# A change to a kernel

A Trainium2 kernel in Tile. Each change is traced through the code before it is run; then its result is given, and at the end why.

## The inputs

From the reference program:

~~~python
kernel_name = 'mk_cond_resid_d2_seqx_r2_4a87ed'
_drawn_inputs = setup_inputs
def setup_inputs(seed: int=0):
    np.random.seed(seed)
    _w = jnp.asarray
    def _rec_inputs():
        import jax
        import jax.numpy as jnp
        _rk = jax.random.key(seed)
        x = -0.000125 + 0.9999 * jax.random.normal(jax.random.fold_in(_rk, 1), (4, 1024, 512), jnp.float32)
        _lenS = 1024 - jax.random.randint(jax.random.fold_in(_rk, 7), (4,), 0, max(1, 1024 // 4) + 1, jnp.int32)
        _lenS2 = 1024 - jax.random.randint(jax.random.fold_in(_rk, 8), (4,), 0, max(1, 1024 // 4) + 1, jnp.int32)
        cond_1024 = 0.00513981 + 1.0024 * jax.random.normal(jax.random.fold_in(_rk, 11), (4, 512), jnp.float32)
        return (x, cond_1024)
    x, cond_1024 = _rec_inputs()
    def _L0_cond_setup():
        import jax, jax.numpy as jnp
        import numpy as np
        IN_FEATURES = 512
        OUT_FEATURES = 512
        BATCH = 32
        SEQ = 512
        EPS = 1e-08
        key = jax.random.key(seed)
        k1, k2, k3 = jax.random.split(key, 3)
        Efou = jax.random.normal(k1, (BATCH, SEQ, IN_FEATURES), dtype=jnp.float32)
        y = jax.random.normal(k2, (BATCH, IN_FEATURES), dtype=jnp.float32)
        weight = jax.random.normal(k3, (IN_FEATURES, OUT_FEATURES), dtype=jnp.float32)
        return {'Efou': Efou, 'y': y, 'weight': weight}
    _L0_cond_all = _L0_cond_setup()
    _L0_cond_in = {k: v for k, v in _L0_cond_all.items() if k in ('weight',)}
    del _L0_cond_all
    def _L1_cond_setup():
        import jax, jax.numpy as jnp
        import numpy as np
        D, HS, HE, E, K = (512, 1024, 512, 8, 2)
        B, T = (4, 512)
        N_SHARED = 1
        key = jax.random.key(seed)
        ks = jax.random.split(key, 9)
        g = lambda k, shape, s: jax.random.normal(k, shape, jnp.float32) * s
        return {'x': g(ks[0], (B, T, D), 1.0), 't_emb': g(ks[1], (B, D), 1.0), 'router_W': g(ks[2], (2 * D, E), 0.01), 'router_bias': jnp.zeros((E,), jnp.float32), 'w1': g(ks[3], (D, HS), 0.02), 'w3': g(ks[4], (D, HS), 0.02), 'w2': g(ks[5], (HS, D), 0.02), 'W1e': g(ks[6], (E, D, HE), 0.02), 'W2e': g(ks[7], (E, HE, D), 0.02)}
    _L1_cond_all = _L1_cond_setup()
    _L1_cond_in = {k: v for k, v in _L1_cond_all.items() if k in ('router_W', 'router_bias', 'w1', 'w3', 'w2', 'W1e', 'W2e')}
    del _L1_cond_all
    return {'x': x, 'cond_1024': cond_1024, 'L0_cond_weight': _L0_cond_in['weight'], 'L1_cond_router_W': _L1_cond_in['router_W'], 'L1_cond_router_bias': _L1_cond_in['router_bias'], 'L1_cond_w1': _L1_cond_in['w1'], 'L1_cond_w3': _L1_cond_in['w3'], 'L1_cond_w2': _L1_cond_in['w2'], 'L1_cond_W1e': _L1_cond_in['W1e'], 'L1_cond_W2e': _L1_cond_in['W2e']}
def setup_inputs(seed=0):
    import zlib
    import numpy as np
    out = dict(_drawn_inputs(seed))
    spreads = {'L1_cond_router_bias': (0.0, 0.769)}
    factors = {'L1_cond_router_W': 19.985}
    for name, (base, spread) in spreads.items():
        noise = np.random.default_rng([zlib.crc32(name.encode()), seed]).standard_normal(out[name].shape)
        drawn = base * np.exp(spread * noise) if base else spread * noise
        out[name] = jnp.asarray(drawn.astype(out[name].dtype))
    for name, factor in factors.items():
        out[name] = (out[name] * factor).astype(out[name].dtype)
    return out
~~~

## The kernel

This version passes the check below. Parts that the changes do not touch are left out, as marked.

~~~python
import math
from contextlib import ExitStack
import concourse.bass as bass
import concourse.tile as tile
from concourse import mybir
from concourse._compat import with_exitstack
from concourse.bass import ds, ts
FP = mybir.dt.float32
I32 = mybir.dt.int32
U32 = mybir.dt.uint32
AF = mybir.ActivationFunctionType
ALU = mybir.AluOpType
AX = mybir.AxisListType
P = 128
Q = 32
TB = 512
GS = 256
EPS = 1e-8
DENOM_MIN = 1e-9
LOWEST = -3.0e38
TAIL = 2
WARM = 5
@with_exitstack
def kernel_body(
# ... lines 25 to 33 left out
    w2: bass.AP,
    w1e: bass.AP,
    w2e: bass.AP,
    out: bass.AP,
):
    nc = tc.nc
    B, S, D = x.shape
    HS = w1.shape[1]
    E, _, HE = w1e.shape
    N = B * S
    KC = D // P
    NB = N // TB
    NS = TB // P
    NT = N // P
    BPB = S // TB
    HSC = HS // P
    HC = HE // P
    SUB = GS // P
    SEGS = GS // Q
    SURE = 2 * N // GS
    NSLOT = SURE + E - 1
    ROWS = NSLOT * GS
    LINES = ROWS // Q
# ... lines 57 to 62 left out
    const = ctx.enter_context(tc.tile_pool(name="const", bufs=1))
    big_pool = ctx.enter_context(tc.tile_pool(name="big", bufs=1))
    keep = ctx.enter_context(tc.tile_pool(name="keep", bufs=1))
    shw = ctx.enter_context(tc.tile_pool(name="shw", bufs=1))
    dram = ctx.enter_context(tc.tile_pool(name="dram", bufs=1, space=bass.MemoryType.DRAM))
    ps_a = ctx.enter_context(tc.tile_pool(name="ps_a", bufs=4, space=bass.MemoryType.PSUM))
    ps_b = ctx.enter_context(tc.tile_pool(name="ps_b", bufs=1, space=bass.MemoryType.PSUM))
    def bank_a(name):
        return ps_a.tile([P, TB], FP, tag="a", name=name)
    turns = []
    def bank_b(name, n=None):
        if n is None:
            n = len(turns) % 4
            turns.append(name)
        return ps_b.tile([P, TB], FP, tag=f"b{n}", name=name)
    x1_d = dram.tile([N, D], FP, name="x1_d")
    ys_d = dram.tile([ROWS, D], FP, name="ys_d")
    base_d = dram.tile([early * TB, D], FP, name="base_d")
    w1e_d = dram.tile([E * P, KC * HE], FP, name="w1e_d")
    tok_d = dram.tile([ROWS, 1], I32, name="tok_d")
    x1_segs = x1_d.rearrange("n (g c) -> (n g) c", c=P)
    def rows_to_features(eng, tile_ap, dram_2d):
        v = dram_2d.rearrange("(g k j) o -> g j k o", g=KC, k=KC, j=Q)
        for g in range(KC):
            eng.dma_start(out=tile_ap[ts(g, Q)], in_=v[g])
    def load_segments(eng, tile_ap, dram_rows):
        v = dram_rows.rearrange("(q i) (g c) -> g i q c", i=Q, c=P)
        for g in range(KC):
            eng.dma_start(out=tile_ap[ts(g, Q)], in_=v[g])
    def store_segments(eng, dram_rows, tile_ap):
        v = dram_rows.rearrange("(q i) (g c) -> g i q c", i=Q, c=P)
        for g in range(KC):
            eng.dma_start(out=v[g], in_=tile_ap[ts(g, Q)])
    big = [big_pool.tile([P, KC, TB], FP, name=f"big{i}") for i in range(early)]
    PAIRS = early // 2
    idx = [const.tile([P, NT], I32, name=f"idx{i}") for i in range(2)]
    gate = [const.tile([P, NT], FP, name=f"gate{i}") for i in range(2)]
    addr = [const.tile([P, NT], I32, name=f"addr{i}") for i in range(2)]
    owner = const.tile([1, NSLOT], I32, name="owner")
    spare = const.tile([1, 1], I32, name="spare")
    toks = const.tile([P, LINES], I32, name="toks")
    toks_raw = const.tile([P, LINES], I32, name="toks_raw")
    bias_sb = const.tile([P, E], FP, name="bias_sb")
    score = const.tile([P, NT, E], FP, name="score")
    dmod = const.tile([P, KC * B], FP, name="dmod")
    t_logit = const.tile([P, B, E], FP, name="t_logit")
    w13 = [shw.tile([P, KC, HS], FP, name=f"w{i}_sb") for i in (1, 3)]
    w2_sb = shw.tile([P, HSC, D], FP, name="w2_sb")
    SEG = TB // Q * P
    seg3 = shw.tile([P, 3 * SEG], FP, name="seg3")
    w0t = shw.tile([P, KC * D], FP, name="w0t")
    x1T6 = keep.tile([P, KC, TB], FP, name="x1T6")
    zeros = w0t[:, 3 * KC // 2 * TB // 2 :]
    lin_ctx = ctx.enter_context(ExitStack())
    lin0 = lin_ctx.enter_context(tc.tile_pool(name="lin0", bufs=1))
    late2 = lin_ctx.enter_context(tc.tile_pool(name="late2", bufs=2))
    lin = lin_ctx.enter_context(tc.tile_pool(name="lin", bufs=2))
    cond_sb = late2.tile([B, D], FP, tag="partial", name="cond_sb")
    cond_p = late2.tile([B, KC, P], FP, tag="partial", name="cond_p")
    w0sq = lin0.tile([P, KC, KC, P], FP, tag="w0sq", name="w0sq")
    ident4 = lin0.tile([B, B], FP, name="ident4")
    w0_sb = w0t.rearrange("p (k d) -> p k d", k=KC)
    condT = lin0.tile([P, KC, B], FP, name="condT")
    ysT = lin0.tile([P, KC, B], FP, name="ysT")
    ys2 = lin0.tile([P, KC, Q], FP, name="ys2")
    var = lin0.tile([P, KC * B], FP, name="var")
    newt = lin0.tile([P, KC * B], FP, name="newt")
    prod = lin0.tile([P, KC, B, E], FP, name="prod")
    rw_sb = lin0.tile([P, KC, E], FP, name="rw_sb")
    rw_pad = lin0.tile([P, KC, Q], FP, name="rw_pad")
    fold = lin0.tile([P, E], FP, name="fold")
    segs, xTs, x1T = {}, {}, {}
    HALF = TB // 2
    HU, KH, TH = HSC // 2, KC // 2, TB // 2
    def new_seg(blk):
        segs[blk] = seg3[:, ts((blk + 1) % 3, SEG)].rearrange("p (q c) -> p q c", c=P)
    def load_segments_part(eng, blk, lo, n, g):
        v = x_f[ds(blk * TB + lo, n)].rearrange("(q i) (g c) -> g i q c", i=Q, c=P)
        eng.dma_start(out=segs[blk][ts(g, Q), ds(lo // Q, n // Q)], in_=v[g])
    def load_x(eng, blk):
        new_seg(blk)
        for g in range(KC):
            load_segments_part(eng, blk, 0, TB, g)
    def load_w0(eng, g, lo, hi):
        v = w0.rearrange("(g k j) o -> g j k o", g=KC, k=KC)
        eng.dma_start(out=w0_sb[ts(g, Q), lo:hi, :], in_=v[g][:, lo:hi, :])
    nc.sync.dma_start(out=cond_sb, in_=cond)
    new_seg(0)
    for g in range(KC):
        load_w0(nc.sync, g, 0, 1)
    for g in range(KC):
        load_segments_part(nc.scalar, 0, 0, HALF, g)
    for g in range(KC):
        load_w0(nc.sync, g, 1, KC)
    idle = x1T6[:, 0, :]
    nc.vector.memset(idle, 0.0)
    pz = bank_b("pz")
    for _ in range(WARM // 2):
        nc.tensor.matmul(pz, lhsT=idle[:, :P], rhs=idle, start=True, stop=True)
    nc.scalar.activation(newt, idle[:, : KC * B], AF.Square)
    nc.gpsimd.memset(ident4, 0.0)
# ... lines 164 to 166 left out
    ones = const.tile([P, 2 * P], FP, name="ones")
    nc.gpsimd.memset(ones, 1.0)
    nc.gpsimd.memset(fold, 0.0)
    for k in range(KC):
# ... lines 171 to 178 left out
        )
    rows_to_features(nc.gpsimd, rw_sb, router_w[ds(D, D)])
    nc.gpsimd.memset(rw_pad, 0.0)
    rows_to_features(nc.gpsimd, rw_pad[:, :, :E], router_w[:D])
# ... lines 183 to 195 left out
    before = const.tile([P, P], FP, name="before")
# ... lines 197 to 200 left out
    falling = const.tile([P, NT, E], FP, name="falling")
    for e in range(E):
        nc.gpsimd.memset(falling[:, :, e : e + 1], float(E - e))
    steps = const.tile([P, NSLOT], FP, name="steps")
    nc.gpsimd.iota(steps, pattern=[[1, NSLOT]], base=0, channel_multiplier=0, allow_small_or_imprecise_dtypes=True)
    token = const.tile([P, NT], I32, name="token")
    nc.gpsimd.iota(token, pattern=[[P, NT]], base=0, channel_multiplier=1)
    part = const.tile([P, 1], FP, name="part")
# ... lines 209 to 212 left out
    def by_chunk(ap):
        return ap.rearrange("p (g k j) -> p k g j", g=KC, k=KC)
    def new_wm(b):
        return lin.tile([P, KC, KC, P], FP, tag="wm", name=f"wm{b}")
    def modulate(wm, b, k):
        nc.vector.tensor_scalar(
            wm[:, k].rearrange("p k (g j) -> p k g j", g=KC),
            by_chunk(w0_sb[:, k, :]),
            ysT[:, k, b : b + 1],
            None,
            ALU.mult,
        )
    def new_xT(blk):
        xTs[blk] = lin.tile([P, KC, TB], FP, tag="xT", name=f"xT{blk}")
    def turn_x(blk, k, lo=0, n=TB):
        nc.vector.transpose(xTs[blk][:, k, ds(lo, n)], segs[blk][:, ds(lo // Q, n // Q), ts(k, Q)])
# ... lines 229 to 254 left out
    norm_part = late2.tile([P, TB], FP, tag="partial", name="norm_part")
    def norm_by_chunk():
        pn = bank_b("pn")
        for k in range(KC):
            nc.tensor.matmul(
                pn[ts(k, Q)],
                lhsT=ys2[:, k, :],
                rhs=w0sq[:, k].rearrange("p c f -> p (c f)"),
                start=True,
                stop=True,
                tile_position=(0, k * Q),
            )
        nc.scalar.activation(norm_part, pn, AF.Copy)
# ... lines 268 to 291 left out
    def residual(blk, oc, pa):
        b = blk // BPB
        nc.vector.scalar_tensor_tensor(
            x1T[blk][:, oc, :], pa, dmod[:, ds(oc * B + b, 1)], xTs[blk][:, oc, :], ALU.mult, ALU.add
        )
    def turn_back(blk, ks):
        if blk not in backs:
            backs[blk] = late2.tile([P, TB // Q, P], FP, tag="back", name=f"back{blk}")
        for k in ks:
            nc.vector.transpose(backs[blk][:, :, ts(k, Q)], x1T[blk][:, k, :])
        if ks[-1] == KC - 1:
            store_segments(nc.sync, x1_d[ts(blk, TB)], backs[blk])
    partial = {}
    def logits_by_chunk(blk):
# ... lines 306 to 315 left out
        partial[blk] = late2.tile([P, TB], FP, tag="partial", name=f"partial{blk}")
        nc.scalar.activation(partial[blk], pq, AF.Copy)
    prs = {}
    def fold_logits(blk, s):
        if s == 0:
            prs[blk] = bank_b(f"pr{blk}")
        nc.tensor.matmul(prs[blk][:, ds(s * E, E)], lhsT=partial[blk][:, ts(s, P)], rhs=fold, start=True, stop=True)
        if s == NS - 1:
            b = blk // BPB
            nc.vector.tensor_tensor(
                score[:, ts(blk, NS), :],
                prs[blk][:, : NS * E].rearrange("p (s e) -> p s e", e=E),
                t_logit[:, b : b + 1, :].to_broadcast([P, NS, E]),
                ALU.add,
            )
    LO, HI = slice(0, TH), slice(TH, TB)
    t_of = {}
    t_tiles = [w0t[:, : 3 * KH * TH]]
    begun = set()
    def token_sum(blk):
        b = x1T[blk]
        nc.vector.tensor_tensor(b[:, :KH, HI], b[:, KH:, HI], b[:, :KH, HI], ALU.subtract)
        begun.add(blk)
    def token_sums(blk):
        b = x1T[blk]
        k1, k2 = slice(0, KH), slice(KH, KC)
        v = t_tiles[blk % 2].rearrange("p (n k t) -> p n k t", n=3, k=KH)
        t1, t2, t4 = (v[:, n] for n in range(3))
        sub = lambda o, i0, i1: nc.vector.tensor_tensor(o, i0, i1, ALU.subtract)
        if blk not in begun:
            token_sum(blk)
        nc.vector.tensor_tensor(t2, b[:, k1, HI], b[:, k1, LO], ALU.add)
        sub(t1, b[:, k2, HI], t2)
        sub(t4, b[:, k2, LO], t2)
        t_of[blk] = (t1, t2, b[:, k1, HI], t4)
    def s_views(i, u):
        n = KH * P
        return [seg3[:, ds(((u * 2 + i) * 3 + m) * n, n)].rearrange("p (k c) -> p k c", k=KH) for m in range(3)]
    def weight_sums(u, matrices=(0, 1)):
        for i in matrices:
            s1, s2, s4 = s_views(i, u)
            a11, a12, a21, a22 = (
                w13[i][:, k, ts(2 * u + m, P)] for m in range(2) for k in (slice(0, KH), slice(KH, KC))
            )
            nc.vector.tensor_tensor(s1, a21, a22, ALU.add)
            nc.vector.tensor_tensor(s2, s1, a11, ALU.subtract)
            nc.vector.tensor_tensor(a21, a11, a21, ALU.subtract)
            nc.vector.tensor_tensor(s4, a12, s2, ALU.subtract)
    backs = {}
    for blk in range(NB):
# ... lines 366 to 370 left out
        else:
            x1T[blk] = lin0.tile([P, KC, TB], FP, tag="w0sq", name=f"x1T{blk}")
# ... lines 373 to 375 left out
        def product(oc, k, lo=0, n=TB):
            nc.tensor.matmul(
                pas[oc][:, ds(lo, n)],
                lhsT=wms[b][:, k, oc, :],
                rhs=xTs[blk][:, k, ds(lo, n)],
                start=(k == 0),
                stop=(k == KC - 1),
            )
# ... lines 384 to 430 left out
    def wide(v):
        return v.unsqueeze(2).to_broadcast([P, NT, E])
    later = {}
    rt_ctx = ctx.enter_context(ExitStack())
    def pair_tile(name):
        return later["row"].tile([P, 2, D], FP, tag="row", name=name)
    def open_pools():
        lin_ctx.close()
        later["row"] = ctx.enter_context(tc.tile_pool(name="row", bufs=4))
        sums = ctx.enter_context(tc.tile_pool(name="sums", bufs=1))
        hs = sums.tile([P, 3 * TH], FP, name="hs")
        more = sums.tile([P, 11 * TH], FP, name="more")
        later["hs"] = [hs[:, ts(n, TH)] for n in range(3)]
        later["more"] = [more[:, ts(n, TH)] for n in range(11)] + [falling.rearrange("p t e -> p (t e)")]
        work = ctx.enter_context(tc.tile_pool(name="work", bufs=1))
        t_tiles.append(work.tile([P, 3 * KH * TH], FP, name="t1"))
        hgh = work.tile([P, 3, 2 * TB], FP, name="hgh")
        later["both"] = [hgh[:, i : i + 2, :].rearrange("p i (m t) -> p i m t", m=2) for i in range(2)]
        later["g"] = hgh[:, 1, :]
        later["h"] = [hgh[:, 2 * i, :] for i in range(2)]
        rt = rt_ctx.enter_context(tc.tile_pool(name="rt", bufs=1))
        for name in ("sel", "hit", "one", "two"):
            later[name] = rt.tile([P, NT, E], FP, name=name)
        for name in ("picked", "run"):
            later[name] = rt.tile([P, E, NT], FP, name=name)
        for name in ("top", "den", "live", "half"):
            later[name] = rt.tile([P, NT], FP, name=name)
        for name in ("cnt", "shift", "ns", "upto"):
            later[name] = rt.tile([P, E], FP, name=name)
        later["last"] = rt.tile([P, E + 1], FP, name="last")
        later["full"] = rt.tile([P, E, N // GS], FP, name="full")
        later["edge"] = rt.tile([P, N // GS], FP, name="edge")
        later["own"] = rt.tile([P, NSLOT, E], FP, name="own")
        later["ownf"] = rt.tile([P, NSLOT], FP, name="ownf")
        later["high"] = [rt.tile([P, NT], I32, name=f"high{i}") for i in range(2)]
        later["low"] = [rt.tile([P, NT], I32, name=f"low{i}") for i in range(2)]
        later["addr"] = addr
        later["toks_raw"] = toks_raw
    def sigmoid():
        nc.scalar.activation(score, score, AF.Sigmoid)
    def pick(onehot):
        sel, hit, top = later["sel"], later["hit"], later["top"]
        nc.vector.tensor_reduce(top, sel, AX.X, ALU.max)
        nc.vector.tensor_tensor(hit, sel, wide(top), ALU.is_equal)
        nc.vector.tensor_tensor(hit, hit, falling, ALU.mult)
        nc.vector.tensor_reduce(top, hit, AX.X, ALU.max)
        nc.vector.tensor_tensor(onehot, falling, wide(top), ALU.is_equal)
    def pick_first():
        nc.vector.tensor_tensor(later["sel"], score, bias_sb.unsqueeze(1).to_broadcast([P, NT, E]), ALU.add)
        pick(later["one"])
    def pick_second():
        one, two, sel = later["one"], later["two"], later["sel"]
        nc.vector.scalar_tensor_tensor(sel, one, LOWEST, sel, ALU.mult, ALU.add)
        pick(two)
    def count():
        one, two, picked, run, last, cnt = (later[n] for n in ("one", "two", "picked", "run", "last", "cnt"))
        nc.vector.tensor_tensor(picked.rearrange("p e t -> p t e"), one, two, ALU.add)
        nc.vector.tensor_tensor_scan(
            run.rearrange("p e t -> p (e t)"), ones, picked.rearrange("p e t -> p (e t)"), 0.0, ALU.mult, ALU.add
        )
        nc.vector.memset(last[:, 0:1], 0.0)
        nc.vector.tensor_copy(last[:, 1:].unsqueeze(2), run[:, :, NT - 1 : NT])
        nc.vector.tensor_tensor(cnt, last[:, 1:], last[:, :E], ALU.subtract)
    def across():
        pp = bank_a("pp")
        later["pp"] = pp
        nc.tensor.matmul(pp[:, :E], lhsT=before, rhs=later["cnt"], start=True, stop=True)
        nc.tensor.matmul(pp[:, ds(E, E)], lhsT=ones[:, :P], rhs=later["cnt"], start=True, stop=True)
    def slots_of_experts():
        pp, cnt, shift, last, edge, full, ns, upto, own, ownf = (
            later[n] for n in ("pp", "cnt", "shift", "last", "edge", "full", "ns", "upto", "own", "ownf")
        )
        nc.vector.tensor_tensor(shift, pp[:, :E], last[:, :E], ALU.subtract)
        nc.vector.tensor_copy(cnt, pp[:, ds(E, E)])
        nc.vector.tensor_scalar(edge, steps[:, : N // GS], float(GS), None, ALU.mult)
        nc.vector.tensor_tensor(
            full,
# ... lines 508 to 519 left out
        nc.vector.tensor_reduce(ownf, own, AX.X, ALU.add)
        nc.vector.tensor_scalar(owner, ownf[0:1, :], float(E - 1), None, ALU.min)
        nc.vector.tensor_scalar(spare, upto[0:1, E - 1 : E], float(SURE), None, ALU.subtract)
    def positions():
        run, picked, shift, upto, ns, hit, top = (
            later[n] for n in ("run", "picked", "shift", "upto", "ns", "hit", "top")
        )
        nc.vector.tensor_tensor(upto, upto, ns, ALU.subtract)
        nc.vector.scalar_tensor_tensor(shift, upto, float(GS), shift, ALU.mult, ALU.add)
        nc.vector.tensor_tensor(run, run, picked, ALU.subtract)
        nc.vector.tensor_tensor(run, run, shift.unsqueeze(2).to_broadcast([P, E, NT]), ALU.add)
        for onehot, i in ((later["one"], 0), (later["two"], 1)):
            nc.vector.tensor_tensor(hit, onehot, run.rearrange("p e t -> p t e"), ALU.mult)
            nc.vector.tensor_reduce(top, hit, AX.X, ALU.add)
            nc.vector.tensor_copy(idx[i], top)
    def halves():
        for i in range(2):
            nc.vector.tensor_scalar(later["high"][i], idx[i], 5, None, ALU.arith_shift_right)
            nc.vector.tensor_scalar(later["low"][i], idx[i], Q - 1, None, ALU.bitwise_and)
    def gates():
        hit, den, live, top, half = (later[n] for n in ("hit", "den", "live", "top", "half"))
        for onehot, g in ((later["one"], gate[0]), (later["two"], gate[1])):
            nc.vector.tensor_tensor(hit, onehot, score, ALU.mult)
            nc.vector.tensor_reduce(g, hit, AX.X, ALU.add)
        nc.vector.tensor_tensor(den, gate[0], gate[1], ALU.add)
        nc.vector.tensor_scalar(live, den, DENOM_MIN, None, ALU.is_gt)
        nc.vector.tensor_scalar(den, den, DENOM_MIN, None, ALU.add)
        nc.vector.reciprocal(top, den)
        nc.vector.tensor_tensor(top, top, live, ALU.mult)
        nc.vector.tensor_scalar(half, live, -0.5, 0.5, ALU.mult, ALU.add)
        for g in gate:
            nc.vector.tensor_tensor(g, g, top, ALU.mult)
            nc.vector.tensor_tensor(g, g, half, ALU.add)
            nc.vector.tensor_scalar(g, g, third, None, ALU.mult)
    def load_spare():
        later["spare"] = nc.values_load(spare[0:1, 0:1], min_val=0, max_val=E - 1)
    scatters = []
    def scatter(first, n):
        part_ = slice(first, first + n)
        for i in range(2):
            nc.vector.scalar_tensor_tensor(
                later["addr"][i][:, part_],
                later["low"][i][:, part_],
                float(LINES),
                later["high"][i][:, part_],
                ALU.mult,
                ALU.add,
            )
        for t in range(first, first + n):
            for i in range(2):
                ins = nc.gpsimd.indirect_dma_start(
                    out=tok_d,
                    out_offset=bass.IndirectOffsetOnAxis(ap=later["addr"][i][:, t : t + 1].bitcast(U32), axis=0),
                    in_=token[:, t : t + 1],
                    in_offset=None,
                    bounds_check=ROWS - 1,
                )
                for other in scatters:
                    tc.declare_no_dep(ins.ins, other.ins, reason="positions are distinct")
                scatters.append(ins)
    def read_tokens():
        raw = later["toks_raw"]
        v = tok_d.rearrange("(i l) o -> i (l o)", i=Q)
        for g in range(KC):
            nc.sync.dma_start(out=raw[ts(g, Q)], in_=v)
    def segment_index(lo, hi):
        nc.vector.tensor_scalar(toks[:, lo:hi], later["toks_raw"][:, lo:hi], float(KC), part, ALU.mult, ALU.add)
    pumps, passed = {}, []
    def pump():
        if not passed:
            return
        for works in pumps.get(passed[0], ()):
            for work in works:
                work()
        passed[0] += 1
    held, base = {}, {}
    def as_pair(rows_d, first):
        return rows_d[ds(first, 2 * P)].rearrange("(s p) d -> p s d", p=P)
    def fetch_pairs(blk, tiles=None, eng=nc.sync):
        base[blk] = tiles or [pair_tile(f"base{blk}_{m}") for m in range(2)]
        for m, r in enumerate(base[blk]):
            eng.dma_start(out=r, in_=as_pair(x1_d, blk * TB + m * TH))
    def out_tiles(u):
        return later["more"][3 * u : 3 * u + 3]
    def out_sums(u):
        t1, t2, t4 = out_tiles(u)
        b1, b2 = w2_sb[:, 2 * u, :], w2_sb[:, 2 * u + 1, :]
        b11, b12, b21, b22 = b1[:, LO], b1[:, HI], b2[:, LO], b2[:, HI]
        nc.vector.tensor_tensor(b12, b22, b12, ALU.subtract)
        nc.vector.tensor_tensor(t2, b12, b11, ALU.add)
        nc.vector.tensor_tensor(t1, b22, t2, ALU.subtract)
        nc.vector.tensor_tensor(t4, b21, t2, ALU.subtract)
    class Shared:
        sums = {}
        def __init__(self, blk, u):
            self.blk, self.u = blk, u
            self.has_seven = self.begun = False
            self.final = blk == NB - 1 and u == HU - 1
            self.closes = u == (HU - 2 if blk == NB - 1 else HU - 1)
        def product(self, out, i, n, start):
            blk, u = self.blk, self.u
            b = x1T[blk]
            k1, k2 = slice(0, KH), slice(KH, KC)
            c1, c2 = ts(2 * u, P), ts(2 * u + 1, P)
            w = w13[i]
            if n == 1:
                lhs, rhs = w[:, k1, c1], b[:, k1, LO]
            elif n == 2:
                lhs, rhs = w[:, k2, c1], b[:, k2, LO]
            else:
                t1, t2, t3, t4 = t_of[blk]
                s1, s2, s4 = s_views(i, u)
                lhs, rhs = {
                    3: (s4, b[:, k2, HI]),
                    4: (w[:, k2, c2], t4),
                    5: (s1, t1),
                    6: (s2, t2),
                    7: (w[:, k1, c2], t3),
                }[n]
            for k in range(KH):
                nc.tensor.matmul(
                    out,
                    lhsT=lhs[:, k, :],
                    rhs=rhs[:, k, :],
                    start=start and k == 0,
                    stop=k == KH - 1,
                    skip_group_check=not start,
                )
        def pair(self, bank, n, start):
            for spot, i in enumerate(self.turn):
                self.product(bank[:, spot], i, n, start and spot == 0)
        def begin(self):
            if self.begun:
                return
            self.begin_chain()
            self.begin_two()
        def bank(self, name):
            return bank_a(f"{name}_{self.blk}_{self.u}").rearrange("p (i t) -> p i t", i=2)
        def begin_chain(self):
            self.turn = (1, 0) if self.at % 2 == 0 else (0, 1)
            self.chain = self.bank("ch")
            self.pair(self.chain, 1, True)
        def begin_two(self):
            self.two = self.bank("tw")
            self.pair(self.two, 2, True)
            self.begun = True
        def sevens(self):
            self.seven = self.bank("se")
            self.pair(self.seven, 7, True)
            self.has_seven = True
        def evict(self, m, cols):
            nc.scalar.activation(self.both[:, :, m, cols], self.chain, AF.Copy)
        def add(self, bank, m, cols):
            r = self.both[:, :, m, cols]
            nc.vector.tensor_tensor(r, bank, r, ALU.add)
        def rest(self, prev, task, following=None):
            self.both = later["both"][self.at % 2]
            g, h = (self.both[:, self.turn.index(i)] for i in range(2))
            gate_bank, value_bank = (self.chain[:, self.turn.index(i)] for i in range(2))
            self.h = h
            none = (lambda: None, lambda: None)
            if prev is not None:
                parts = prev.parts()
            else:
                parts = [(following.begin_chain, none[1]), (following.begin_two, none[1]), none, none]
            self.evict(0, LO)
            self.pair(self.chain, 6, False)
            if not self.has_seven:
                self.sevens()
            self.add(self.two, 0, LO)
            pump()
            self.evict(1, LO)
            mm, drain = parts[0]
            mm()
            drain()
            self.pair(self.chain, 5, False)
            self.evict(1, HI)
            mm, drain = parts[1]
            mm()
            self.add(self.seven, 1, HI)
            drain()
            pump()
            self.pair(self.chain, 3, False)
            nc.scalar.activation(g[:, 0, HI], gate_bank, AF.Silu)
            nc.scalar.activation(g[:, 0, LO], g[:, 0, LO], AF.Silu)
            mm, drain = parts[2]
            mm()
            nc.vector.tensor_tensor(h[:, 0, HI], g[:, 0, HI], value_bank, ALU.mult)
            nc.vector.tensor_tensor(h[:, 0, LO], g[:, 0, LO], h[:, 0, LO], ALU.mult)
            drain()
            task(2 * self.at)
            pump()
            self.pair(self.seven, 4, False)
            mm, drain = parts[3]
            mm()
            self.add(self.seven, 1, LO)
            nc.scalar.activation(g[:, 1, :], g[:, 1, :], AF.Silu)
            drain()
            nc.vector.tensor_tensor(h[:, 1, :], g[:, 1, :], h[:, 1, :], ALU.mult)
            if not self.final:
                self.hidden_sums()
            task(2 * self.at + 1)
            pump()
        def hidden_sums(self):
            s1, s2, s4 = later["hs"]
            h = self.h
            a11, a12, a21, a22 = h[:, 0, LO], h[:, 1, LO], h[:, 0, HI], h[:, 1, HI]
            nc.vector.tensor_tensor(s1, a21, a22, ALU.add)
            nc.vector.tensor_tensor(s2, s1, a11, ALU.subtract)
            nc.vector.tensor_tensor(a21, a11, a21, ALU.subtract)
            nc.vector.tensor_tensor(s4, a12, s2, ALU.subtract)
        def parts(self):
            return [(lambda i=i: self.seconds(i), lambda i=i: self.drain(i)) for i in range(4)]
        def seconds(self, part):
            blk, u, h = self.blk, self.u, self.h
# ... lines 735 to 739 left out
            chain, two, seven, four = self.bank2
            a11, a12, a21, a22 = h[:, 0, LO], h[:, 1, LO], h[:, 0, HI], h[:, 1, HI]
            b1, b2 = w2_sb[:, 2 * u, :], w2_sb[:, 2 * u + 1, :]
            s1, s2, s4 = later["hs"]
            t1, t2, t4 = out_tiles(u)
            for out, a, b, start in (
                [(chain, a11, b1[:, LO], True), (two, a12, b2[:, LO], u == 0)],
                [(seven, a21, b1[:, HI], u == 0), (chain, s2, t2, False)],
                [(chain, s1, t1, False)],
                [(chain, s4, b2[:, HI], False), (four, a22, t4, u == 0)],
            )[part]:
                for s in range(2):
                    nc.tensor.matmul(
                        out[:, s],
                        lhsT=a[:, ts(s, P)],
                        rhs=b,
                        start=start and s == 0,
                        stop=True,
                        skip_group_check=not (start and s == 0),
                    )
        def drain(self, part):
            blk = self.blk
            chain, two, seven, four = self.bank2
            each = [(chain, 0, LO)], [(chain, 1, LO)], [(chain, 1, HI)], [(chain, 0, HI)]
            whole = [(two, 0, LO)], [(seven, 1, HI)], [(seven, 1, LO)], [(four, 1, LO)]
            for bank, m, half in each[part] + (whole[part] if self.closes else []):
                r = base[blk][m][:, :, half]
                nc.vector.scalar_tensor_tensor(r, bank, third, r, ALU.mult, ALU.add)
            if part == 3 and self.closes and blk < NB - 1:
                self.store()
        def finish(self):
# ... lines 771 to 781 left out
            for s in range(NS):
                r = base[blk][s // 2][:, s % 2]
                nc.vector.scalar_tensor_tensor(r, banks[s], third, r, ALU.mult, ALU.add)
                eng = (nc.sync, nc.scalar)[s % 2]
                eng.dma_start(out=out_f[ds(blk * TB + s * P, P)], in_=r)
        def store(self):
            blk = self.blk
            for m, r in enumerate(base[blk]):
                nc.sync.dma_start(out=as_pair(base_d if blk < early else out_f, blk * TB + m * TH), in_=r)
    weights, rows, xg = {}, {}, {}
    def expert(j):
        weights[j] = ((big[2], big[3]), (big[4], big[5]), (big[1], big[0]))[j % PAIRS]
        return nc.values_load(owner[0:1, j : j + 1], engines=[mybir.EngineType.SP], min_val=0, max_val=E - 1)
    def fetch_first(j):
        ev = expert(j)
        v = w1e_d.rearrange("(e p) (k h) -> e p k h", e=E, k=KC)
        nc.sync.dma_start(out=weights[j][0], in_=v[ds(ev, 1)][0])
    def arrange(e, g):
        v = w1e.rearrange("e (g k j) h -> e g j k h", g=KC, k=KC, j=Q)
        nc.scalar.dma_start(
            out=w1e_d[ds(e * P + g * Q, Q)].rearrange("j (k h) -> j k h", k=KC), in_=v[e, g]
        )
    def fetch_second(j):
        ev = expert(j)
        nc.sync.dma_start(out=weights[j][1], in_=w2e.rearrange("e (k p) d -> e p k d", p=P)[ds(ev, 1)][0])
    def fetch_weights(j):
        fetch_first(j)
        fetch_second(j)
    def gather_early(j, lo, n):
        segment_index(j * SEGS + lo, j * SEGS + lo + n)
        gather_rows(j, lo, n)
    def gather_rows(j, lo=0, n=SEGS):
        seg = later["xseg"][j % 3]
        for q in range(lo, lo + n):
            c = j * SEGS + q
            nc.gpsimd.indirect_dma_start(
                out=seg[:, q, :],
                out_offset=None,
                in_=x1_segs,
                in_offset=bass.IndirectOffsetOnAxis(ap=toks[:, c : c + 1].bitcast(U32), axis=0),
                bounds_check=N * KC - 1,
            )
        rows[j] = seg
    def turn_rows(j):
        xg[j] = later["xg"][j % 2]
        for k in range(KC):
            nc.vector.transpose(xg[j][:, k, :], rows[j][:, :, ts(k, Q)])
    class Slot:
        def __init__(self, j):
            self.j, self.end = j, NSLOT
        def begin(self):
            self.h = later["h"][self.at % 2].rearrange("p (c t) -> p c t", c=HC)
            self.stage1(0)
        def stage1(self, c):
            j = self.j
            per = TB // GS
            i = c % per
            if i == 0:
                self.ph = ps_a.tile([P, per, GS], FP, tag="a", name=f"ph{j}_{c}")
            for k in range(KC):
                nc.tensor.matmul(
                    self.ph[:, i],
                    lhsT=weights[j][0][:, k, ts(c, P)],
                    rhs=xg[j][:, k, :],
                    start=(k == 0),
                    stop=(k == KC - 1),
                )
            if i == per - 1:
                nc.scalar.activation(self.h[:, ds(c - i, per), :], self.ph, AF.Gelu)
        def rest(self, prev, task):
            parts = [lambda mm=mm, drain=drain: (mm(), drain()) for mm, drain in prev.parts()]
            parts[0]()
            self.stage1(1)
            if self.j + 1 < self.end:
                turn_rows(self.j + 1)
            if self.j + 3 < self.end:
                gather_rows(self.j + 3)
            self.blocks()
            self.row_sum()
            parts[1]()
            self.stage1(2)
            parts[2]()
            self.weight_sums()
            self.stage1(3)
            parts[3]()
            if self.j + 3 < self.end and self.j != SURE - 1:
                fetch_first(self.j + 3)
            task(2 * self.at)
            task(2 * self.at + 1)
        def blocks(self):
            k1, k2 = slice(0, HC // 2), slice(HC // 2, HC)
            t1, t2 = slice(0, P), slice(P, GS)
            h, w = self.h, weights[self.j][1]
            self.a11, self.a12, self.a21, self.a22 = h[:, k1, t1], h[:, k2, t1], h[:, k1, t2], h[:, k2, t2]
            self.b11, self.b12, self.b21, self.b22 = w[:, k1, LO], w[:, k1, HI], w[:, k2, LO], w[:, k2, HI]
            g = later["g"].rearrange("p (n k t) -> p n k t", k=HC // 2, t=P)
            self.s1, self.s2, self.s4, self.s3 = (g[:, n] for n in range(4))
            v = t_tiles[0].rearrange("p (n k t) -> p n k t", n=3, k=HC // 2)
            self.t1, self.t2, self.t4 = (v[:, n] for n in range(3))
        def row_sum(self):
            nc.vector.tensor_tensor(self.s3, self.a11, self.a21, ALU.subtract)
        def weight_sums(self):
            nc.vector.tensor_tensor(self.t1, self.b12, self.b11, ALU.subtract)
            nc.vector.tensor_tensor(self.t2, self.b22, self.t1, ALU.subtract)
            nc.vector.tensor_tensor(self.b12, self.b22, self.b12, ALU.subtract)
        def other_sums(self):
            nc.vector.tensor_tensor(self.t4, self.b21, self.t2, ALU.subtract)
            nc.vector.tensor_tensor(self.s1, self.a21, self.a22, ALU.add)
            nc.vector.tensor_tensor(self.s2, self.s1, self.a11, ALU.subtract)
            nc.vector.tensor_tensor(self.s4, self.a12, self.s2, ALU.subtract)
        def product(self, out, a, b, start):
            for k in range(HC // 2):
                nc.tensor.matmul(
                    out,
                    lhsT=a[:, k, :],
                    rhs=b[:, k, :],
                    start=start and k == 0,
                    stop=k == HC // 2 - 1,
                    skip_group_check=not start,
                )
        def evict(self, r, cols):
            nc.scalar.activation(self.r[r][:, cols], self.chain[:, LO], AF.Copy)
        def add(self, r, cols, half):
            nc.vector.tensor_tensor(self.r[r][:, cols], self.other[:, half], self.r[r][:, cols], ALU.add)
        def parts(self):
            return [(part, lambda: None) for part in (self.part0, self.part1, self.part2, self.part3)]
        def part0(self):
            j = self.j
            self.pair = pair_tile(f"yr{j}")
            self.r = [self.pair[:, s] for s in range(SUB)]
            self.chain, self.other = bank_b(f"yc{j}"), bank_b(f"yo{j}")
            self.other_sums()
            self.product(self.chain[:, LO], self.a11, self.b11, True)
            self.evict(0, LO)
            self.product(self.other[:, HI], self.s3, self.b12, True)
        def part1(self):
            self.product(self.chain[:, LO], self.s2, self.t2, False)
            self.evict(1, LO)
            self.product(self.other[:, LO], self.a12, self.b21, False)
            self.add(0, LO, LO)
        def part2(self):
            self.product(self.chain[:, LO], self.s1, self.t1, False)
            self.evict(1, HI)
            self.add(1, HI, HI)
        def part3(self):
            j = self.j
            self.product(self.chain[:, LO], self.s4, self.b22, False)
            self.evict(0, HI)
            self.product(self.other[:, HI], self.a22, self.t4, False)
            self.add(1, LO, HI)
            nc.scalar.dma_start(out=as_pair(ys_d, j * GS), in_=self.pair)
            if j + 3 < self.end and j != SURE - 2:
                fetch_second(j + 3)
    picks = {}
    order = []
    def gather_picks(t):
        if t < early * NS and t % 2 == 0:
            n = t // 2 % 5
            pair = big[early - 1][:, 2 * n : 2 * n + 2, :] if n < 2 else pair_tile(f"sum{t}")
# ... lines 941 to 944 left out
        spot = len(order) % 8 * 2
        order.append(t)
        picks[t] = [big[1 + (spot + i) // KC][:, (spot + i) % KC, :] for i in range(2)]
        for i in range(2):
            at = later["addr"][i][:, t : t + 1]
            nc.vector.tensor_copy(at, idx[i][:, t : t + 1])
            nc.gpsimd.indirect_dma_start(
                out=picks[t][i],
                out_offset=None,
                in_=ys_d,
                in_offset=bass.IndirectOffsetOnAxis(ap=at.bitcast(U32), axis=0),
                bounds_check=ROWS - 1,
            )
    def add_picks(t):
        for i, y in enumerate(picks.pop(t)):
            r = held[t // 2][:, t % 2]
            nc.vector.scalar_tensor_tensor(r, y, gate[i][:, t : t + 1], r, ALU.mult, ALU.add)
        if t < early * NS and t % 2 == 1:
            nc.sync.dma_start(out=as_pair(out_f, (t - 1) * P), in_=held.pop(t // 2))
    def open_slot_pools():
        rt_ctx.close()
        slot = ctx.enter_context(tc.tile_pool(name="slot", bufs=1))
        xg0 = slot.tile([P, KC, GS], FP, name="xg0")
        xg1 = t_tiles[1][:, : KC * GS].rearrange("p (k t) -> p k t", k=KC)
        later["xg"] = [xg0, xg1]
        later["segs"] = slot.tile([P, 3 * SEGS, P], FP, name="xsegs")
        later["xseg"] = [later["segs"][:, ts(i, SEGS), :] for i in range(3)]
    last_blk = NB - 1
    def reload_last():
        fetch_pairs(early, base[early], nc.gpsimd)
        load_segments(nc.gpsimd, later["segs"][:, : TB // Q, :], x1_d[ts(last_blk, TB)])
    def reload_w2():
        nc.sync.dma_start(out=w2_sb[:, HSC - 2, HI], in_=w2[ds((HSC - 2) * P, P), HI])
    def spare_pair(i):
        return later["segs"].rearrange("p q c -> p (q c)")[:, ts(i, 2 * D)].rearrange("p (s d) -> p s d", s=2)
    def turn_last():
        x1T[last_blk] = big[0]
        for k in range(KC):
            nc.vector.transpose(big[0][:, k, :], later["segs"][:, : TB // Q, ts(k, Q)])
        fetch_pairs(last_blk, [spare_pair(m) for m in range(2)])
    units = [Shared(blk, u) for blk in range(early) for u in range(HU)]
    units += [Slot(j) for j in range(SURE)]
    late = len(units)
    units += [Shared(blk, u) for blk in range(early, NB) for u in range(HU)]
    for i, unit in enumerate(units):
        unit.at = i
    tasks = {i: [] for i in range(2 * len(units))}
    def run_tasks(i):
        for task in tasks[i]:
            task()
    def clear_rows(i):
        nc.scalar.dma_start(out=ys_d[ds(SURE * GS + i * P, P)], in_=zeros)
    for u, work in (
        (0, [lambda: out_sums(0)]),
        (1, [lambda: weight_sums(3, (0,))]),
        (2, [lambda: weight_sums(3, (1,)), lambda: out_sums(1)]),
        (3, [sigmoid, pick_first]),
        (4, [pick_second]),
        (5, [lambda: out_sums(2), count]),
        (6, [across, slots_of_experts]),
        (7, [lambda: out_sums(3), positions]),
        (8, [halves, gates, load_spare]),
        (6 * HU + 2, [lambda: nc.vector.memset(zeros, 0.0)]),
        (8 * HU + 1, [lambda: fetch_weights(0)]),
        (6 * HU + 2, [read_tokens]),
        (6 * HU + 4, [open_slot_pools]),
        (10 * HU + 3, [lambda: segment_index(3 * SEGS, LINES)]),
        (10 * HU + 1, [lambda: fetch_first(1)]),
        (10 * HU + 4, [lambda: fetch_first(2)]),
        (10 * HU + 4, [lambda: turn_rows(0)]),
        (2 * early * HU - 1, [lambda: fetch_second(1)]),
        (2 * early * HU, [lambda: fetch_second(2)]),
        (2 * late, [reload_last]),
        (2 * late - 1, [lambda: token_sum(early)]),
        (2 * late + 3, [turn_last]),
        (2 * late + 5, [lambda: token_sums(last_blk)]),
        (2 * (late + HU + 1), [reload_w2]),
    ):
        tasks[u] += work
    for i in range((NSLOT - SURE) * SUB):
        tasks[6 * HU + 4 + i].append(lambda i=i: clear_rows(i))
    for i in range(6):
        tasks[6 * HU + 4 + 2 * i].append(lambda i=i: gather_early(i // 2, i % 2 * SEGS // 2, SEGS // 2))
    for i in range(NT // 2):
        tasks[9 + i].append(lambda i=i: scatter(2 * i, 2))
    for i in range(E * KC):
        tasks[2 * HU + 2 + i * 5 // 8].append(lambda i=i: arrange(i // KC, i % KC))
    for blk in range(1, early):
        tasks[2 * blk * HU - 3].append(lambda blk=blk: token_sums(blk))
    for blk in range(early):
        tasks[2 * blk * HU].append(lambda blk=blk: fetch_pairs(blk))
    mine = list(range(early * NS))
    mine = [early * NS + i for i in range(NS)] + mine[:-NS] + list(range(NT - NS, NT)) + mine[-NS:]
    points = 4 * TAIL * HU
    for i, t in enumerate(mine):
        p = i * (points - 7) // len(mine)
        pumps.setdefault(p, ([], []))[1].append(lambda t=t: gather_picks(t))
        pumps.setdefault(p + 6, ([], []))[0].append(lambda t=t: add_picks(t))
    for s in range(NS):
        fold_logits(NB - 2, s)
# ... lines 1045 to 1049 left out
    weight_sums(2)
    open_pools()
    prev = None
    for u, unit in enumerate(units):
        if u == late:
            for n in tc.Switch(later["spare"], E):
                prev.end = SURE + n
                last = prev
                if n > 1:
                    fetch_second(SURE + 1)
                if n > 2:
                    fetch_first(SURE + 2)
                for j in range(SURE, SURE + n):
                    slot = Slot(j)
                    slot.at, slot.end = prev.at + 1 + j - SURE, SURE + n
                    slot.begin()
                    slot.rest(last, lambda i: None)
                    last = slot
                for mm, drain in last.parts():
                    mm()
                    drain()
            prev = None
        if u > 0:
            unit.begin()
        if u == late:
            passed.append(0)
            base[early] = [spare_pair(2), pair_tile("base1")]
            token_sums(early)
            unit.sevens()
        if prev is None:
            unit.rest(prev, run_tasks, units[u + 1])
        else:
# ... lines 1082 to 1084 left out
_INS = [
# ... lines 1086 to 1096 left out
_OUTS = [((4, 1024, 512), "float32")]
def kernel(**inputs):
# ... lines 1099 to 1102 left out
    from concourse.bass_utils import run_bass_kernel_spmd as _run
    nc = _bacc.Bacc("TRN2", target_bir_lowering=False, num_devices=1)
    arrays, args = {}, []
    for name in _INS:
        a = _np.ascontiguousarray(inputs[name])
        arrays[f"in_{name}_dram"] = a
        args.append(nc.dram_tensor(f"in_{name}_dram", a.shape, _mybir.dt.from_np(a.dtype), kind="ExternalInput").ap())
    for i, (shape, dtype) in enumerate(_OUTS):
        dt = _mybir.dt.from_np(_np.dtype(dtype))
        args.append(nc.dram_tensor(f"out_{i}_dram", shape, dt, kind="ExternalOutput").ap())
# ... lines 1113 to 1115 left out
    got = tuple(r.results[0][f"out_{i}_dram"] for i in range(len(_OUTS)))
    return got[0]
~~~

## The check

Each version is built for the chip and then run in the instruction-level simulator with its race detector on. The run must end, and the outputs must be finite and agree with the reference within bounds. A version can fail by a data race, a semaphore race, a deadlock, NaN or inf, wrong values, a read of memory that it has not written, or a refusal by the build. The simulator fills memory that was never written with NaN and refuses most reads of bytes that still belong to an earlier tile. Tile gives a tile its slot at its first write; tiles of one tag take their slots in the order in which the code first writes them, while other ready work may be reordered; a deadlock over slots is found when the kernel is built.

## Change 1, to the kernel above

~~~diff
--- before.py
+++ after.py
@@ -78,7 +78,6 @@
     x1_d = dram.tile([N, D], FP, name="x1_d")
     ys_d = dram.tile([ROWS, D], FP, name="ys_d")
     base_d = dram.tile([early * TB, D], FP, name="base_d")
-    w1e_d = dram.tile([E * P, KC * HE], FP, name="w1e_d")
     tok_d = dram.tile([ROWS, 1], I32, name="tok_d")
     x1_segs = x1_d.rearrange("n (g c) -> (n g) c", c=P)
     def rows_to_features(eng, tile_ap, dram_2d):
@@ -537,10 +536,12 @@
             nc.vector.tensor_scalar(later["high"][i], idx[i], 5, None, ALU.arith_shift_right)
             nc.vector.tensor_scalar(later["low"][i], idx[i], Q - 1, None, ALU.bitwise_and)
     def gates():
-        hit, den, live, top, half = (later[n] for n in ("hit", "den", "live", "top", "half"))
+        hit = later["hit"]
         for onehot, g in ((later["one"], gate[0]), (later["two"], gate[1])):
             nc.vector.tensor_tensor(hit, onehot, score, ALU.mult)
             nc.vector.tensor_reduce(g, hit, AX.X, ALU.add)
+    def norm_gates():
+        den, live, top, half = (later[n] for n in ("den", "live", "top", "half"))
         nc.vector.tensor_tensor(den, gate[0], gate[1], ALU.add)
         nc.vector.tensor_scalar(live, den, DENOM_MIN, None, ALU.is_gt)
         nc.vector.tensor_scalar(den, den, DENOM_MIN, None, ALU.add)
@@ -613,7 +614,7 @@
         sums = {}
         def __init__(self, blk, u):
             self.blk, self.u = blk, u
-            self.has_seven = self.begun = False
+            self.has_seven = self.begun = self.taken = False
             self.final = blk == NB - 1 and u == HU - 1
             self.closes = u == (HU - 2 if blk == NB - 1 else HU - 1)
         def product(self, out, i, n, start):
@@ -653,6 +654,9 @@
                 return
             self.begin_chain()
             self.begin_two()
+        @property
+        def both(self):
+            return later["both"][self.at % 2]
         def bank(self, name):
             return bank_a(f"{name}_{self.blk}_{self.u}").rearrange("p (i t) -> p i t", i=2)
         def begin_chain(self):
@@ -673,7 +677,6 @@
             r = self.both[:, :, m, cols]
             nc.vector.tensor_tensor(r, bank, r, ALU.add)
         def rest(self, prev, task, following=None):
-            self.both = later["both"][self.at % 2]
             g, h = (self.both[:, self.turn.index(i)] for i in range(2))
             gate_bank, value_bank = (self.chain[:, self.turn.index(i)] for i in range(2))
             self.h = h
@@ -682,7 +685,8 @@
                 parts = prev.parts()
             else:
                 parts = [(following.begin_chain, none[1]), (following.begin_two, none[1]), none, none]
-            self.evict(0, LO)
+            if not self.taken:
+                self.evict(0, LO)
             self.pair(self.chain, 6, False)
             if not self.has_seven:
                 self.sevens()
@@ -713,6 +717,9 @@
             mm, drain = parts[3]
             mm()
             self.add(self.seven, 1, LO)
+            if following is not None:
+                following.evict(0, LO)
+                following.taken = True
             nc.scalar.activation(g[:, 1, :], g[:, 1, :], AF.Silu)
             drain()
             nc.vector.tensor_tensor(h[:, 1, :], g[:, 1, :], h[:, 1, :], ALU.mult)
@@ -794,13 +801,9 @@
         return nc.values_load(owner[0:1, j : j + 1], engines=[mybir.EngineType.SP], min_val=0, max_val=E - 1)
     def fetch_first(j):
         ev = expert(j)
-        v = w1e_d.rearrange("(e p) (k h) -> e p k h", e=E, k=KC)
-        nc.sync.dma_start(out=weights[j][0], in_=v[ds(ev, 1)][0])
-    def arrange(e, g):
-        v = w1e.rearrange("e (g k j) h -> e g j k h", g=KC, k=KC, j=Q)
-        nc.scalar.dma_start(
-            out=w1e_d[ds(e * P + g * Q, Q)].rearrange("j (k h) -> j k h", k=KC), in_=v[e, g]
-        )
+        va = w1e.rearrange("e (g k j) h -> e g j k h", g=KC, k=KC, j=Q)
+        for g in range(KC):
+            nc.sync.dma_start(out=weights[j][0][ts(g, Q)], in_=va[ds(ev, 1), g][0])
     def fetch_second(j):
         ev = expert(j)
         nc.sync.dma_start(out=weights[j][1], in_=w2e.rearrange("e (k p) d -> e p k d", p=P)[ds(ev, 1)][0])
@@ -854,7 +857,7 @@
             self.stage1(1)
             if self.j + 1 < self.end:
                 turn_rows(self.j + 1)
-            if self.j + 3 < self.end:
+            if self.j + 3 < self.end and self.j != SURE - 1:
                 gather_rows(self.j + 3)
             self.blocks()
             self.row_sum()
@@ -864,7 +867,7 @@
             self.weight_sums()
             self.stage1(3)
             parts[3]()
-            if self.j + 3 < self.end and self.j != SURE - 1:
+            if self.j + 3 < self.end and self.j not in (SURE - 2, SURE - 1):
                 fetch_first(self.j + 3)
             task(2 * self.at)
             task(2 * self.at + 1)
@@ -1002,8 +1005,9 @@
         (4, [pick_second]),
         (5, [lambda: out_sums(2), count]),
         (6, [across, slots_of_experts]),
-        (7, [lambda: out_sums(3), positions]),
-        (8, [halves, gates, load_spare]),
+        (7, [lambda: out_sums(3), positions, halves]),
+        (8, [load_spare, gates]),
+        (9, [norm_gates]),
         (6 * HU + 2, [lambda: nc.vector.memset(zeros, 0.0)]),
         (8 * HU + 1, [lambda: fetch_weights(0)]),
         (6 * HU + 2, [read_tokens]),
@@ -1027,8 +1031,6 @@
         tasks[6 * HU + 4 + 2 * i].append(lambda i=i: gather_early(i // 2, i % 2 * SEGS // 2, SEGS // 2))
     for i in range(NT // 2):
         tasks[9 + i].append(lambda i=i: scatter(2 * i, 2))
-    for i in range(E * KC):
-        tasks[2 * HU + 2 + i * 5 // 8].append(lambda i=i: arrange(i // KC, i % KC))
     for blk in range(1, early):
         tasks[2 * blk * HU - 3].append(lambda blk=blk: token_sums(blk))
     for blk in range(early):
@@ -1056,8 +1058,10 @@
                 prev.end = SURE + n
                 last = prev
                 if n > 1:
+                    fetch_first(SURE + 1)
                     fetch_second(SURE + 1)
                 if n > 2:
+                    gather_rows(SURE + 2)
                     fetch_first(SURE + 2)
                 for j in range(SURE, SURE + n):
                     slot = Slot(j)
~~~

### Trace

1. Hunks in order.
- `w1e_d` (DRAM scratch) is removed.
- `gates` is split. `norm_gates` takes `den, live, top, half`; `hit` stays with `gates`.
- `Shared.__init__` gains `taken`. `both` becomes a property over `later["both"]` (views of `hgh`), and the assignment in `rest` goes.
- `rest`: the first `evict(0, LO)` becomes conditional. When `following` is given, its evict is issued after `self.add(self.seven, 1, LO)`.
- `fetch_first`: four SP DMAs straight from `w1e` into `weights[j][0]`. `arrange` and its tasks go.
- `Slot.rest`: no `gather_rows` at j = SURE-1, no `fetch_first` at j = SURE-2.
- Tasks: `halves` moves to 7, `load_spare, gates` are at 8, `norm_gates` is at 9.
- Switch body: `fetch_first(SURE + 1)` for n > 1, `gather_rows(SURE + 2)` for n > 2.

2. Constants. N = 4096, TB = 512, NB = 8, KC = 4, HSC = 8, HU = 4, GS = 256, SURE = 32, NSLOT = 39. `early` sits in a left-out line. The weights table names big[0] to big[5] and `j % PAIRS` with `PAIRS = early // 2` indexes three pairs, so early = 6. Then late = 24 + 32 = 56.

3. Does the new `fetch_first` deliver the same bytes? Formerly `arrange` put `w1e[e, g*128 + k*32 + j, h]` into row `e*P + g*Q + j`, column (k h). The load then gave partition g*32+j, chunk k. Now `va[ds(ev, 1), g][0]` has shape [32, 4, 512] over (j k h), and the target `weights[j][0][ts(g, Q)]` is [32, 4, 512] because HE = TB = 512. For g = 0, j = 0, k = 1 the source row is 32 and the target is partition 0, chunk 1. For g = 3, j = 31, k = 3 the source row is 384+96+31 = 511 and the target is partition 127, chunk 3. The mapping is identical. The four targets are disjoint partitions 0-31 to 96-127, together covering the tile.
   Legality: a register offset on an input's leading dim is what `fetch_second` uses on `w2e`, and the integer g adds a constant. Dim 0 of the SBUF side is the partition dim and runs are 512 fp32 long, so descriptors number 128 per DMA, far under the 65,535 per-engine limit in the Trainium skill's DMA page. ev is bounded to 0..7, so the last row is 7*512+511, inside `w1e`.

4. Does anything still name `w1e_d` or `arrange`? The printed users were `fetch_first`, `arrange` and the tasks loop, all edited. The order of scratch write before read disappears with the scratch; `w1e` is only read.

5. When are overwritten weight tiles dead? `fetch_weights(0)` stays at task 33 and writes big[2], big[3]. x1T of blocks 2 and 3 is last needed by units up to 15, tasks up to 31. Later fetches keep their places except j = 33, taken next.

6. Main loop near the end. Slot 29 issues `gather_rows(32)` and `fetch_first(32)`; its `part3`, in slot 30's `rest`, issues `fetch_second(32)`. Slot 30 issues `gather_rows(33)` and now no `fetch_first(33)`. Slot 30's `part3` skips `fetch_second(33)` through `j != SURE - 2`. Slot 31 issues neither gather nor first fetch for 34, and `turn_rows(32)` uses rows[32] from slot 29.

7. Switch trips by hand.
- n = 0: only slot 31's parts run, with end = 32. Its `part3` fetches nothing.
- n = 1: slot 32 uses weights[32] and xg[32], both ready; end = 33 stops `turn_rows(33)`.
- n = 2: `fetch_first(33)` and `fetch_second(33)` write big[2], big[3]. Slot 30 read big[2] in its own `stage1(3)` and big[3] in its parts, issued in slot 31's `rest`, both earlier. rows[33] came from slot 30; `turn_rows(33)` runs in slot 32.
- n = 3: `gather_rows(34)` fills xseg[1], whose earlier content, slot 31's rows, was turned in slot 30. `fetch_first(34)` writes big[4], read last by slot 31's `stage1(3)`. `fetch_second(34)` comes from slot 31's `part3` since 34 < 35. Slot 33 turns rows[34], written in the same case.
- n = 7: slot 32 gathers and fetches 35, up to slot 35 for 38; `self.j` is above SURE-1, so the new conditions do not bite.

   Can a Python dict leak from another case? `rows[34]`, `weights[33]` and `weights[34]` are set before use in every case that uses them.

8. Does the later code need the dropped gather or fetch? `reload_last` at task 112 overwrites `segs`; nothing reads slot 34's rows when n < 3. Gather indices in `toks` were completed by `segment_index(3 * SEGS, LINES)` at task 43. No consumer is left without a writer.

9. Router tasks. `positions` writes idx at 7 and `halves` follows in the same list, reading idx and writing high/low. `scatter(0, 2)` is appended to task 9 and reads those. `gates` at 8 reads `one`, `two`, `score` and writes gate. `norm_gates` at 9 uses `top`, whose last earlier user was `positions`. The rt pool closes at task 28. `add_picks`, the printed consumer of gate, runs only after unit 56. The arithmetic keeps its order, so this hunk closes.

10. The `both` property. `later["both"]` holds hgh[:, 0:2] and hgh[:, 1:3]: the two share hgh[:, 1]. Could the early evict spoil the current unit? At unit 0, turn is (1, 0), so g = hgh[:, 1], h = hgh[:, 0]. At unit 1, turn is (0, 1), so g = hgh[:, 1], h = hgh[:, 2]. The evict writes `both[:, :, 0, LO]`, that is g[:, 0, LO] and hgh[:, 2]'s first quarter. Unit 0's last read of g[:, 0, LO] is `h[:, 0, LO] = g[:, 0, LO] * h[:, 0, LO]`, issued before the `parts[2]` drain. What remains touches g[:, 1, :] only, at columns 512 to 1023. Tile orders the ACT write after that VectorE read, so the overlap closes.

11. At unit 56 (even) the same layout holds, with following 57 using hgh[:, 2]. Slots used h = hgh[:, 0] and hgh[:, 2], g = hgh[:, 1]; all their parts are traced inside the Switch, earlier. `hidden_sums` reads hgh[:, 0], writes its `a21` quarter in place and writes `hs`, leaving hgh[:, 2] untouched.

12. Is the evicted value right? `following.begin_chain` ran at parts[0], setting `turn` and `chain` with product 1 only. In the following's `rest`, product 6 is the next write to chain, and `taken` skips a second evict. So evict(0, LO) sees product 1 in both versions. `unit.begin()` at u+1 returns because `begin_two` set `begun`. `at` is assigned to every unit before the loop.

13. PSUM slots: no bank is added. The new ACT read of the following's chain bank waits on product 1, and no instruction needed by it waits on a later release. Five banks of tag a are requested by units 0 and 1 over four slots; `two` of unit 0 is freed by its add, independent of the new evict. The bank's read and product 6 are same-tile and ordered, so no collision arises.

14. The else branch of the unit loop is left out. Printed calls pass `following` only where prev is None, and the verdict does not lean on the rest. `seconds` is partly left out too; it reads `self.h`, still set in `rest`.

15. The riskiest new access is the early evict into shared hgh[:, 1]; it closes by `nc.vector.tensor_tensor(h[:, 0, LO], g[:, 0, LO], h[:, 0, LO], ALU.mult)` standing before it. The moved Switch fetches have dead targets and complete writers. No fault was found, so the forecast is a pass.

Verdict before the run: it passes the check (chance of passing: 88 in 100).

### Result

The version passed the check. It also gave the right result on a Trainium2 chip.

## Why change 1 passed

A near version read memory that it had not written, or went out of bounds:

~~~text
RuntimeError: Attempt to read data for sbuf tensor hgh_795 (id: 84) accessed memory that's potentially conflicting with
  - wm2_444 (line 215, id: 63)
  - wm3_560 (line 215, id: 70)
~~~

From that version to this one:

~~~diff
--- before.py
+++ after.py
@@ -615,5 +615,5 @@
         def __init__(self, blk, u):
             self.blk, self.u = blk, u
-            self.has_seven = self.begun = False
+            self.has_seven = self.begun = self.taken = False
             self.final = blk == NB - 1 and u == HU - 1
             self.closes = u == (HU - 2 if blk == NB - 1 else HU - 1)
@@ -686,5 +686,5 @@
             else:
                 parts = [(following.begin_chain, none[1]), (following.begin_two, none[1]), none, none]
-            if not self.begun:
+            if not self.taken:
                 self.evict(0, LO)
             self.pair(self.chain, 6, False)
@@ -720,4 +720,5 @@
             if following is not None:
                 following.evict(0, LO)
+                following.taken = True
             nc.scalar.activation(g[:, 1, :], g[:, 1, :], AF.Silu)
             drain()
~~~

The easiest place to break was the first write of `both[:, :, 0, LO]` for each unit. The product 1 that starts the chain is copied there by `evict(0, LO)`, and later `self.add(self.two, 0, LO)` reads it back. Change 1 makes that copy conditional and lets the preceding unit issue it through `following.evict(0, LO)`, only where `following` is given.

The flag `taken` says exactly that: it is set beside the early copy and nowhere else, so `if not self.taken:` skips only a copy already issued.

The near version tested `if not self.begun:`. `begin_two` sets `begun` for every unit that has begun, whether or not any predecessor evicted for it. Then `rest` skips the copy in units that were not served early, probably the first unit already. The add reads bytes of `hgh` never written by that tile. The message fits: a read of `hgh_795` finds bytes still belonging to `wm2_444` and `wm3_560`, tiles of the `lin` pool that `open_pools` closes before allocating `hgh`. Which unit's read raised it is not printed. The rule, that the simulator refuses most reads of bytes that still belong to an earlier tile, comes from the check and the message.

The early copy itself spares live data: the preceding unit's last use of `g[:, 0, LO]` stands before it.

The trace in hindsight. Steps 10 and 12 decided it: the early evict's target is dead, and `taken` skips only the second copy.

Step 13 is false in "Five banks of tag a are requested by units 0 and 1 over four slots". With both units' chain, two and seven, the code requests six; the seven of unit 1 comes in its own `rest`. The closing still stands, since unit 0's banks are drained by then.

Step 11 is false in "all their parts are traced inside the Switch, earlier". The parts of slots 0 to 30 are traced in the next slot's `rest`, and only those from slot 31 on are traced inside the Switch; all of them stand before unit 56, so that closing stands too.

Step 2 inferred `early` = 6 from the weights table, its line being left out; step 14 set aside the left-out else branch. The result settles both doubts for this run: the rerouted fetches and the early evict gave right values, also on the chip. The Switch trips by n are not all shown as run.

To carry over. When a copy that initialises a buffer is moved earlier for some units only, check that the flag that skips the old copy is set by that early copy itself, and that the target's last reader stands before it.
